# A change to a kernel

A Trainium2 kernel in raw Bass. Each change is traced through the code before it is run; then its result is given, and at the end why.

## The inputs

From the reference program:

~~~python
kernel_name = 'mk_adj_resnorm_d2_adj_r2_7dd7e8'
~~~

The reference program's inputs, by name, type and shape:

~~~text
x: float32 [64, 128, 128]
adj: float32 [64, 128, 128]
nodemask: float32 [64, 128]
L0_gnn_W1: float32 [5, 128, 256]
L0_gnn_b1: float32 [5, 256]
L0_gnn_W2: float32 [5, 256, 128]
L0_gnn_b2: float32 [5, 128]
L0_gnn_fusion_w: float32 [5]
L1_gnn_weight: float32 [5, 128, 128]
L1_gnn_w_ih: float32 [384, 128]
L1_gnn_w_hh: float32 [384, 128]
L1_gnn_b_ih: float32 [384]
L1_gnn_b_hh: float32 [384]
~~~

## The kernel

This version passes the check below. Parts that the changes do not touch are left out, as marked.

~~~python
import concourse.bass as bass
from concourse import mybir
from contextlib import ExitStack
B, N, D = 64, 128, 128
GROUPS = [list(range(25)), [0, 1, 2, 3, 4, 5, 6, 7, 8], [0, 9, 10, 11, 12, 13, 14],
          [6, 7, 8, 12, 13, 14], [3, 4, 5, 9, 10, 11]]
NG = len(GROUPS)
FN = 25
NP = 32
PACK = 128 // NP
HID = 256
HC = HID // 128
LAYERS = 5
GATES = 3 * D
EPS = 1e-5
CB = 16
CHUNKS = B // CB
SB = 4
SLOTS = CB // SB
COLS = SB * N
WINDOWS = LAYERS * SLOTS * CHUNKS
PER = LAYERS * SLOTS
TILES = [(0, 4, b) for b in range(0, CB, 4)] + [(1, 8, 0), (1, 8, 8)] + [(g, 16, 0) for g in (2, 3, 4)]
NT = len(TILES)
ROWS = [len(GROUPS[g]) * k for g, k, _ in TILES]
TA = [t for t in range(NT) if TILES[t][0] == 0]
TB = [t for t in range(NT) if TILES[t][0] != 0]
OFF = {}
# ... lines 29 to 33 left out
COLS_A, COLS_B = sum(ROWS[t] for t in TA), sum(ROWS[t] for t in TB)
def runs(nodes):
    out = []
    for i, v in enumerate(nodes):
        if out and v == out[-1][1] + out[-1][2]:
            out[-1][2] += 1
        else:
            out.append([i, v, 1])
    return [tuple(r) for r in out]
def visit_of(k):
    return (k // PER) * SLOTS + k % SLOTS
def layer_of(k):
    return (k % PER) // SLOTS
class Window:
    def __init__(self, k):
        self.k, self.sg, self.i, self.l, self.slot = k, k // PER, k % PER, layer_of(k), k % SLOTS
        self.prev, self.old = (k - 1) % SLOTS, (k - 2) % SLOTS
        self.turn = None if k < 1 else "step" if layer_of(k - 1) < LAYERS - 1 else "leave"
        self.out = None if k < 2 else "step" if layer_of(k - 2) < LAYERS - 1 else "leave"
        coming = visit_of(k + 2) if k + 2 < WINDOWS else B // SB
        self.enter = coming if layer_of(k + 2) == 0 and coming < B // SB else None
        self.feed = self.out == "step" or self.enter is not None
        self.left = visit_of(k - 2) if self.out == "leave" else None
        self.turned = None if self.out != "step" else (k - 2) // PER * (PER - SLOTS) + (k - 2) % PER
class Plan:
    Y, HA, HB, SA, SB, OA, OB, GATHER, BACK, REST = 3, 4, 5, 6, 7, 7, 8, 9, 10, (12, 13)
    ROWS = 17
    DEGREES, POWER, SCALED, SPREAD = 8, 10, 11, 12
    ONES = {2: 0, 5: 1, 11: 2, 13: 3}
    STATS1 = {11: 0, 14: 1, 15: 2, 16: 3}
    APPLY1 = {12: [(0, 0)], 13: [(0, 1)], 15: [(1, 0)], 16: [(1, 1), (2, 0)], 17: [(2, 1), (3, 0)], 18: [(3, 1)]}
    STATS2 = {3: 0, 4: 1, 6: 2, 7: 3}
    APPLY2 = {4: [(0, 0)], 5: [(0, 1)], 6: [(1, 0)], 7: [(1, 1)], 9: [(2, 0), (2, 1)], 10: [(3, 0)], 11: [(3, 1)]}
HALVES = (range(SB // 2), range(SB // 2, SB))
EVERY = range(SB)
def made(k):
    return k + 2 if k % PER == SLOTS - 1 else k if k % PER == SLOTS else k + 1
def first_window(visit):
    return visit // SLOTS * PER + visit % SLOTS
def coming_in(k):
    return ALL_WINDOWS[k].enter if 2 <= k < WINDOWS else None
def next_chunk(w):
    return w.sg + 1 if w.sg + 1 < CHUNKS else None
def stats1(w):
    c = next_chunk(w)
    return None if c is None or w.i not in Plan.STATS1 else c * SLOTS + Plan.STATS1[w.i]
def apply1(w):
    c = w.sg if w.i < 2 else w.sg + 1
    return [] if c == 0 or c >= CHUNKS else [(c * SLOTS + j, HALVES[h]) for j, h in Plan.APPLY1.get(w.i, [])]
def stats2(w):
    return None if w.sg == 0 or w.i not in Plan.STATS2 else (w.sg - 1) * SLOTS + Plan.STATS2[w.i]
def apply2(w):
    return [] if w.sg == 0 else [((w.sg - 1) * SLOTS + j, HALVES[h]) for j, h in Plan.APPLY2.get(w.i, [])]
ALL_WINDOWS = [Window(k) for k in range(WINDOWS)]
def build(nc, x, adj, nodemask, W1, b1, W2, b2, fusion_w, weight, w_ih, w_hh, b_ih, b_hh, out):
    f32, f32r = mybir.dt.float32, mybir.dt.float32r
    ALU, ACT, AX = mybir.AluOpType, mybir.ActivationFunctionType, mybir.AxisListType
    ctx = ExitStack()
    with ctx:
        ctx.enter_context(nc.allow_non_contiguous_dma(reason="small rows of the adjacency"))
        def sb(name, shape, dt=f32):
            return ctx.enter_context(nc.sbuf_tensor(name, shape, dt))
        def sem(name):
            return ctx.enter_context(nc.semaphore(name))
        xn = sb("xn", [128, B, D])
        an = sb("an", [128, B + 1, N], f32r)
        raw = sb("raw", [128, CB, N])
        hT = sb("hT", [128, SLOTS, COLS])
        hhi = sb("hhi", [128, SLOTS, COLS], f32r)
        hlo = sb("hlo", [128, SLOTS, COLS], f32r)
        nat = sb("nat", [128, SB, D])
        er = sb("er", [128, 2, 2, SB, D], f32r)
        ghi = sb("ghi", [128, 2, COLS], f32r)
        glo = sb("glo", [128, 2, COLS], f32r)
        rg = sb("rg", [128, 2, COLS])
        zg = sb("zg", [128, 2, COLS])
        cg = sb("cg", [128, 2, COLS])
# ... lines 111 to 113 left out
        wf = sb("wf", [128, LAYERS, 2, GATES], f32r)
# ... lines 115 to 157 left out
        kept = s2[:].rearrange("p (l q) d -> p l (q d)", l=3)
# ... lines 159 to 162 left out
        P = [ctx.enter_context(nc.psum_tensor(f"p{i}", [128, 512], f32)) for i in range(5)]
        PGL = ctx.enter_context(nc.psum_tensor("pgl", [128, 2 * 512], f32))
        P += [PGL[:, 0:512], PGL[:, 512:1024]]
        P.append(ctx.enter_context(nc.psum_tensor("p7", [128, 512], f32)))
        PR, PH, PZ, PI, PT, PG, PL, PM = P
        both = PGL[:].rearrange("p (q o n) -> p q o n", q=SB, o=2)
        SUMS, STATE = both[:, :, 0, :], both[:, :, 1, :]
        def by_graph(ap):
            return ap.rearrange("p (q n) -> p q n", q=SB)
        WF_BANKS = (3, 4, 6, 0, 3)
        ALONE = dict(adj=(P[0], P[2]), y=(P[5], P[4]), ha=(P[0], P[2]), hb=(P[5], P[3]), s=(P[4], P[1], P[0]),
                     o=(P[2], P[5]))
        BACK0 = (P[4], P[1], P[7], P[2])
        SHARED = dict(adj=(PL, PM), y=(PL, PM), ha=(PL, PM), hb=(PL, PM), s=(PL, PM, PL), o=(PM, PL), f=PM)
        def banks(c):
            return SHARED if c else ALONE
        def b1c(g, c):
            return biasc[:, g * HC + c:g * HC + c + 1]
        BI = NG * HC + NG
# ... lines 182 to 188 left out
        wit_ok, wlt_ok, table_ok, sub_ok, f0_ps, x0_ok, a0_ok, kept_ok = map(sem, (
            "wit_ok", "wlt_ok", "table_ok", "sub_ok", "f0_ps", "x0_ok", "a0_ok", "kept_ok"))
        ident_ok, ac_zero, dve_c, pool_c, exp_ok = map(sem, ("ident_ok", "ac_zero", "dve_c", "pool_c", "exp_ok"))
        prep_t, prep_a, prep_f, prep_hi, prep_lo, fw_ok, b_ok = map(sem, (
            "prep_t", "prep_a", "prep_f", "prep_hi", "prep_lo", "fw_ok", "b_ok"))
        prep_c, deg_ok, pow_ok, am_ok, bda_ok, bdb_ok = map(sem, ("prep_c", "deg_ok", "pow_ok", "am_ok", "bda_ok", "bdb_ok"))
        t_ps, y_ps, h_ps, s_ps, o_ps, f_ps = map(sem, ("t_ps", "y_ps", "h_ps", "s_ps", "o_ps", "f_ps"))
        na_ok, nb_ok, ya_ok, yb_ok, ha_ok, hb0_ok, hb1_ok, sa_ok, sb_ok, oa_ok, ob_ok, x_ok, a_ok = map(sem, (
            "na_ok", "nb_ok", "ya_ok", "yb_ok", "ha_ok", "hb0_ok", "hb1_ok", "sa_ok", "sb_ok", "oa_ok", "ob_ok", "x_ok", "a_ok"))
        r_ps, i_ps, z_ps, T_ps, X_ps, F_ps, G_ps = map(sem, ("r_ps", "i_ps", "z_ps", "T_ps", "X_ps", "F_ps", "G_ps"))
        r_ok, z_ok, n_ok, t1_ok, c_ok, d_ok, e_ok, h_ok = map(sem, ("r_ok", "z_ok", "n_ok", "t1_ok", "c_ok", "d_ok", "e_ok", "h_ok"))
        hi_ok, lo_ok, nat_ok, ghi_ok, glo_ok = map(sem, ("hi_ok", "lo_ok", "nat_ok", "ghi_ok", "glo_ok"))
        bn1, ln1_st, ln1_rs, ln1_ok, sum_ok, bn2, ln2_st, ln2_rs, ln2_ok, out_ok = map(sem, (
            "bn1", "ln1_st", "ln1_rs", "ln1_ok", "sum_ok", "bn2", "ln2_st", "ln2_rs", "ln2_ok", "out_ok"))
        ehi_ok, ehi_act, elo_ok, raw_in = sem("ehi_ok"), sem("ehi_act"), sem("elo_ok"), sem("raw_in")
        gathered, dev1, dev2, ln1_dve, ln1_pool, hT_ok, ln2_dve = map(sem, (
            "gathered", "dev1", "dev2", "ln1_dve", "ln1_pool", "hT_ok", "ln2_dve"))
        eps_ok, sd_ok = sem("eps_ok"), sem("sd_ok")
        inv_ok, last_rs, ln2_pool = sem("inv_ok"), sem("last_rs"), sem("ln2_pool")
        block = ctx.enter_context(nc.Block())
        def tile_rows(dram, c, t):
            g, k, b0 = TILES[t]
            for i, v, n in runs(GROUPS[g]):
                yield i * k, n * k, dram[c * CB + b0:c * CB + b0 + k, v:v + n, :].rearrange("k n d -> n k d")
        def load_adj_rows(eng, c, tiles, done):
            for t in tiles:
                for r0, n, src in tile_rows(adj, c, t):
                    eng.dma_start(ac[r0:r0 + n, c, t, :], src[:, :, 0:FN]).then_inc(done, 16)
        def load_x_rows(eng, c, tiles, done):
            for t in tiles:
                for r0, n, src in tile_rows(x, c, t):
                    eng.dma_start(xt[r0:r0 + n, t, :], src).then_inc(done, 16)
        def load_half(eng, dst, src, b, done, at=None):
            at = b if at is None else at
            eng.dma_start(dst[:, at:at + CB // 2, :], src[b:b + CB // 2, :, :].rearrange("b n d -> n b d")).then_inc(done, 16)
        def store_half(eng, half):
            b = B - SB + half * (SB // 2)
            eng.dma_start(out[b:b + SB // 2, :, :].rearrange("b n d -> n b d"), xn[:, b:b + SB // 2, :]).then_inc(out_ok, 16)
        def load_chunk(eng, c):
            for b in (c * CB, c * CB + CB // 2):
                load_half(eng, xn, x, b, xa_in)
        def load_graphs(eng, c):
            for at in (0, CB // 2):
                load_half(eng, raw, adj, c * CB + at, raw_in, at)
        def group_cols(g):
            mine = [t for t in TB if TILES[t][0] == g]
            return OFF[mine[0]], OFF[mine[-1]] + ROWS[mine[-1]]
        def n_runs(tiles):
            return sum(len(runs(GROUPS[TILES[t][0]])) for t in tiles)
        SP_ADJ, ACT_ADJ, POOL_ADJ = TB[0:2] + TB[3:4] + TA[0:1], TB[2:3] + TA[1:2], TB[4:5] + TA[2:4]
        SP_ADJ1, POOL_ADJ1 = TA, TB
        XT_SP, XT_POOL = TB[0:3], TB[3:5]
        def gather_parts():
            rows_ = fused[:].rearrange("p (b n) -> p b n", n=NP)
            def cols(g):
                a, b = group_cols(g)
                return part[:, a:b]
            yield 1, 0, (rows_[:, :, 0:9].rearrange("p (t k) n -> p t k n", t=2),
                         cols(1).rearrange("p (t n k) -> p t k n", t=2, n=9))
            yield 2, 0, (rows_[:, :, 9:15], cols(2)[:, CB:].rearrange("p (n k) -> p k n", k=CB))
            yield 2, 1, (rows_[:, :, 0:1], cols(2)[:, 0:CB].rearrange("p (n k) -> p k n", k=CB))
            for g in (3, 4):
                v = GROUPS[g][0]
                yield g, 2, (rows_[:, :, v:v + 12].rearrange("p k (s n) -> p s n k", s=2)[:, :, 0:3, :],
                             cols(g).rearrange("p (s n k) -> p s n k", s=2, n=3))
        ADDS = 5
# ... lines 255 to 276 left out
            def leave(visit):
                sp.wait_ge(ln2_ok, visit + 1)
                b = visit * SB
                sp.dma_start(out[b:b + SB, :, :].rearrange("b n d -> n b d"), xn[:, b:b + SB, :]).then_inc(out_ok, 16)
# ... lines 281 to 295 left out
        def counter(eng, signal):
            n = [0]
            def link(ins):
                n[0] += 1
                ins.then_inc(signal, 1)
                eng.wait_ge(signal, n[0])
            return link
        @block.gpsimd
        def _(pool):
# ... lines 305 to 316 left out
            def power(c):
                pool.wait_ge(deg_ok, c + 1)
                for some in (slice(len(TA), NT), slice(0, len(TA))) if c == 0 else (slice(0, NT),):
                    nc.gpsimd.tensor_tensor(dinv[:, c, some], safe[:, some], minus_half[:, some], ALU.pow).then_inc(pow_ok, 1)
            def spread(c):
                pool.wait_ge(am_ok, c + 1)
                if c:
# ... lines 324 to 326 left out
                    nc.gpsimd.tensor_tensor(d, a_t.unsqueeze(3).to_broadcast([ROWS[0], 4, FN, 4]),
                                            ksel[4][0:ROWS[0], :].unsqueeze(1).unsqueeze(1).to_broadcast([ROWS[0], 4, FN, 4]),
                                            ALU.mult).then_inc(bda_ok, 1)
                for t0, nt, pieces in ((4, 2, [(0, 0, 1, 9)]), (6, 1, [(0, 0, 1, 1), (1, 9, 1, 6)]),
                                       (7, 1, [(0, 6, 2, 3)]), (8, 1, [(0, 3, 2, 3)])):
# ... lines 332 to 341 left out
            def ones(visit):
                if visit < SLOTS:
                    pool.wait_ge(a0_in[visit // 2], 16)
                else:
                    pool.wait_ge(raw_in, 32 * (visit // SLOTS))
                ab = an[:, visit * SB:(visit + 1) * SB, :]
                nc.gpsimd.tensor_scalar(ab, raw[:, visit % SLOTS * SB:(visit % SLOTS + 1) * SB, :], 0.0, 0.0, ALU.is_equal, ALU.is_equal).then_inc(a_ok, 1)
            def gather(c):
                pool.wait_ge(oa_ok, c + 1)
                for g, done, (into, these) in gather_parts():
                    pool.wait_ge(ob_ok, (NG - 1) * c + g)
                    if done:
                        pool.wait_ge(gathered, ADDS * c + done)
                    nc.gpsimd.tensor_tensor(into, into, these, ALU.add).then_inc(gathered, 1)
            def low_rows(k):
                visit = ALL_WINDOWS[k].enter
                half = 2 * (visit // SLOTS - 1) + visit % 2 + 1
                pool.wait_ge(ehi_ok if visit % SLOTS < 2 else ehi_act, half)
                pool.wait_ge(G_ps, k + 1)
                nc.gpsimd.tensor_tensor(er[:, visit % 2, 1], xn[:, visit * SB:(visit + 1) * SB, :], er[:, visit % 2, 0],
                                        ALU.subtract).then_inc(elo_ok, 1)
            def norm1(visit):
                o = visit % SLOTS
                pool.wait_ge(ln1_rs, visit + 1)
                for q in HALVES[1]:
                    xq = xn[:, visit * SB + q, :]
                    last = nc.gpsimd.tensor_scalar(xq, xq, rs1[:, o, q:q + 1], nm1[:, o, q:q + 1], ALU.mult, ALU.add)
                last.then_inc(ln1_pool, 1)
            def deviation(ag, rs, nm, done, visit):
                nc.gpsimd.tensor_scalar(rs, ag[:, :, 1], EPS, 1.0, ALU.add, ALU.mult).then_inc(done, 1)
                nc.gpsimd.tensor_scalar(nm, ag[:, :, 0], -1.0, 0.0, ALU.mult, ALU.add).then_inc(done, 1)
                pool.wait_ge(done, 3 * visit + 1)
                nc.gpsimd.tensor_tensor(rs, rs, minus_half[:, 0:SB], ALU.pow).then_inc(done, 1)
                pool.wait_ge(done, 3 * visit + 3)
                return nc.gpsimd.tensor_tensor(nm, nm, rs, ALU.mult)
            def deviation1(visit):
                pool.wait_ge(ln1_st, visit + 1)
                o = visit % SLOTS
                deviation(ag1[:, o], rs1[:, o], nm1[:, o], dev1, visit).then_inc(ln1_rs, 1)
            def deviation2(visit):
                pool.wait_ge(ln2_st, visit + 1)
                o = visit % SLOTS
                deviation(ag2[:, o], rs2[:, o], nm2[:, o], dev2, visit).then_inc(ln2_rs, 1)
# ... lines 385 to 400 left out
            for w in ALL_WINDOWS:
# ... lines 402 to 408 left out
                pool.wait_ge(n_ok, w.k + 1)
                nc.gpsimd.tensor_tensor(dg[:, w.k % 2, :], hT[:, w.slot, :], ng[:, w.k % 2, :], ALU.subtract).then_inc(d_ok, 1)
                if w.k == 0:
                    deviation1(3)
# ... lines 413 to 435 left out
        def _(act):
# ... lines 437 to 439 left out
            act.dma_start(wl, weight.rearrange("l c e -> c l e")).then_inc(wl_in, 16)
            act.dma_start(whr, w_hh.rearrange("(c e) d -> e c d", c=3)).then_inc(whr_in, 16)
            def load_rows(r0, src):
                act.dma_start(rows[r0:r0 + src.shape[0], :], src).then_inc(w_in, 16)
            def high_weights(l):
                act.wait_ge(prep_f, l + 1)
                nc.scalar.copy(wf[:, l, 0, :], P[WF_BANKS[l]][:, 0:GATES]).then_inc(prep_hi, 1)
                if l >= 2:
                    nc.scalar.copy(kept[:, l - 2, :], P[WF_BANKS[l]][:, 0:GATES]).then_inc(kept_ok, 1)
            def adjacency(c):
                act.wait_ge(t_ps, 2 * c + 1)
                bank = banks(c)["adj"][0]
                for t in TA:
                    r, o = ROWS[t], OFF[t]
                    nc.scalar.activation(na[0:r, o:o + r], bank[0:r, o:o + r], ACT.Identity,
                                         scale=dinv[0:r, c, t:t + 1]).then_inc(na_ok, 1)
            def neighbours(c):
                act.wait_ge(y_ps, 2 * c + 1)
                nc.scalar.copy(ya[:], banks(c)["y"][0][:, 0:COLS_A]).then_inc(ya_ok, 1)
            def hidden_a(c):
                for h in range(HC):
                    act.wait_ge(h_ps, 4 * c + 1 + h)
                    nc.scalar.activation(ha[:, h, :], banks(c)["ha"][h][:, 0:COLS_A], ACT.Relu, bias=b1c(0, h)).then_inc(ha_ok, 1)
            def hidden_b1(c):
                act.wait_ge(h_ps, 4 * c + 4)
                for g in range(1, NG):
                    a, b = group_cols(g)
                    last = nc.scalar.activation(hb[:, 1, a:b], banks(c)["hb"][1][:, a:b], ACT.Relu, bias=b1c(g, 1))
                last.then_inc(hb1_ok, 1)
            def second_a(c):
                act.wait_ge(s_ps, 3 * c + 1)
                if c == 1:
                    act.wait_ge(prep_lo, 6)
                nc.scalar.copy(s2[0:ROWS[0], 0:4, :],
                               banks(c)["s"][0][0:ROWS[0], :].rearrange("p (t d) -> p t d", t=4)).then_inc(sa_ok, 1)
            def output_a(c):
                act.wait_ge(o_ps, 2 * c + 1)
                nc.scalar.activation(fused[:].rearrange("p (t k n) -> p t k n", k=PACK, n=NP)[:, :, :, 0:FN],
                                     banks(c)["o"][0][:, 0:COLS_A].rearrange("p (t n k) -> p t k n", t=4, n=FN),
                                     ACT.Relu, bias=fb2[:, 0:1], scale=fw[:, 0:1]).then_inc(oa_ok, 1)
            def output_b(c):
                act.wait_ge(o_ps, 2 * c + 2)
                for g in range(1, NG):
                    a, b = group_cols(g)
                    nc.scalar.activation(part[:, a:b], banks(c)["o"][1][:, a:b], ACT.Relu, bias=fb2[:, g:g + 1],
                                         scale=fw[:, g:g + 1]).then_inc(ob_ok, 1)
            def norm1(visit, some=EVERY):
                o = visit % SLOTS
                if 0 in some:
                    act.wait_ge(ln1_rs, visit + 1)
                for q in some:
                    xq = xn[:, visit * SB + q, :]
                    last = nc.scalar.activation(xq, xq, ACT.Identity, bias=nm1[:, o, q:q + 1], scale=rs1[:, o, q:q + 1])
                if SB - 1 in some or visit < SLOTS:
                    last.then_inc(ln1_ok, 1)
            def norm2(visit, some=EVERY):
                o = visit % SLOTS
                if visit == B // SB - 1:
                    act.wait_ge(last_rs, 1)
                elif 0 in some:
                    act.wait_ge(ln2_rs, visit + 1)
                for q in some:
                    yq = xn[:, visit * SB + q, :]
                    last = nc.scalar.activation(yq, yq, ACT.Identity, bias=nm2[:, o, q:q + 1], scale=rs2[:, o, q:q + 1])
                if SB - 1 in some or visit >= B // SB - 2:
                    last.then_inc(ln2_ok, 1)
# ... lines 506 to 521 left out
            act.wait_ge(prep_t, 4)
            nc.scalar.copy(biasc[:], P[3][:, 128:128 + NG * HC + NG + 6]).then_inc(prep_a, 1)
            act.wait_ge(prep_t, 3)
            nc.scalar.copy(wh[:, 0, :], P[1][:, 0:GATES]).then_inc(prep_hi, 1)
            act.wait_ge(prep_a, 1)
            hidden_a(0)
# ... lines 528 to 534 left out
            high_weights(4)
            nc.scalar.copy(maskc[:], P[3][:, GATES:GATES + B]).then_inc(prep_a, 1)
            def high_state(visit, bank):
                if visit < SLOTS:
                    act.wait_ge(X_ps, visit + 1)
                    nc.scalar.copy(hhi[:, visit % SLOTS, :], bank[:]).then_inc(hi_ok, 1)
                else:
                    act.wait_ge(glo_ok, first_window(visit) + 1)
                    nc.scalar.copy(by_graph(hhi[:, visit % SLOTS, :]), STATE).then_inc(hi_ok, 1)
            def state(visit, bank):
                if visit < SLOTS:
                    act.wait_ge(lo_ok, visit + 1)
                    nc.scalar.copy(hT[:, visit % SLOTS, :], bank[:]).then_inc(hT_ok, 1)
                else:
                    act.wait_ge(lo_ok, first_window(visit) + 1)
                    nc.scalar.copy(by_graph(hT[:, visit % SLOTS, :]), STATE).then_inc(hT_ok, 1)
            def high_rows(visit):
                act.wait_ge(ln1_ok, visit + 1)
                nc.scalar.copy(er[:, visit % 2, 0], xn[:, visit * SB:(visit + 1) * SB, :]).then_inc(ehi_act, 1)
            def aggregated(m, bank):
                act.wait_ge(G_ps, m + 1)
                if coming_in(m - 2) is None:
                    nc.scalar.copy(ghi[:, m % 2, :], bank[:]).then_inc(ghi_ok, 1)
                else:
                    nc.scalar.copy(by_graph(ghi[:, m % 2, :]), SUMS).then_inc(ghi_ok, 1)
            norm1(0, HALVES[0])
            high_state(0, PL)
            norm1(1, HALVES[0])
            aggregated(0, PG)
            state(0, PL)
            high_state(1, PM)
            for w in ALL_WINDOWS:
# ... lines 567 to 585 left out
                    high_state(coming_in(k - 1), None)
                    if coming_in(k - 1) % SLOTS < 2:
                        high_rows(coming_in(k - 1) + 2)
                    state(coming_in(k - 1), None)
                if w.out == "step":
                    act.wait_ge(T_ps, w.turned + 1)
                    nc.scalar.copy(nat[:], PT[:].rearrange("p (b d) -> p b d", b=SB)).then_inc(nat_ok, 1)
                if k == 1:
                    high_state(2, PL)
                act.wait_ge(r_ps, k + 1)
                nc.scalar.activation(rg[:, p, :], PR[:], ACT.Sigmoid, bias=gb[:, 0:1]).then_inc(r_ok, 1)
                for visit, some in apply1(w):
                    norm1(visit, some)
# ... lines 599 to 620 left out
                if w.turn == "step":
                    act.wait_ge(h_ok, k)
                    nc.scalar.copy(hhi[:, w.prev, :], hT[:, w.prev, :]).then_inc(hi_ok, 1)
            final = B // SB - 1
            norm2(final - 3)
# ... lines 626 to 635 left out
        def _(dve):
            link = counter(dve, dve_c)
            TT, TS, STT = nc.vector.tensor_tensor, nc.vector.tensor_scalar, nc.vector.scalar_tensor_tensor
# ... lines 639 to 651 left out
            def degrees(c):
                if c:
                    dve.wait_ge(bda_ok, len(TA) + c - 1)
                    dve.wait_ge(bdb_ok, 4 * c)
                if c == 0:
                    dve.wait_ge(ac_in[c], 16 * n_runs(SP_ADJ))
                    dve.wait_ge(ac_act_in, 16 * n_runs(ACT_ADJ))
                    dve.wait_ge(ac_pool_in[c], 16 * n_runs(POOL_ADJ))
                elif c == 1:
                    dve.wait_ge(ac_in[c], 16 * n_runs(SP_ADJ1))
                    dve.wait_ge(ac_pool_in[c], 16 * n_runs(POOL_ADJ1))
                else:
                    dve.wait_ge(ac_in[c], 16 * n_runs(range(NT)))
                flat = am[:].rearrange("p t m -> p (t m)")
                TT(flat, ac[:, c].rearrange("p t m -> p (t m)"), member[:].rearrange("p t m -> p (t m)"),
                   ALU.mult).then_inc(prep_c, 1)
                dve.wait_ge(prep_c, 5 * c - (c > 0) + 1)
                TT(flat, flat, unit[:].rearrange("p t m -> p (t m)"), ALU.add).then_inc(prep_c, 1)
                dve.wait_ge(prep_c, 5 * c - (c > 0) + 2)
                nc.vector.reduce_sum(deg[:], am[:], AX.X).then_inc(prep_c, 1)
                dve.wait_ge(prep_c, 5 * c - (c > 0) + 3)
                STT(safe[:], deg[:], 0.0, deg[:], ALU.is_equal, ALU.add).then_inc(deg_ok, 1)
                TS(zero[:], deg[:], 0.0, None, ALU.not_equal).then_inc(prep_c, 1)
            def scaled(c):
                dve.wait_ge(pow_ok, c + 2)
                dve.wait_ge(prep_c, 5 * c - (c > 0) + 4)
                TT(dinv[:, c, :], dinv[:, c, :], zero[:], ALU.mult).then_inc(prep_c, 1)
                dve.wait_ge(prep_c, 5 * c - (c > 0) + 5)
                TT(am[:], am[:], dinv[:, c, :].unsqueeze(2).to_broadcast(am[:].shape), ALU.mult).then_inc(am_ok, 1)
            def scaled_part(tiles):
                part_ = slice(tiles[0], tiles[-1] + 1)
                dve.wait_ge(pow_ok, 1 if tiles is TB else 2)
                dve.wait_ge(prep_c, 4)
                link(TT(dinv[:, 0, part_], dinv[:, 0, part_], zero[:, part_], ALU.mult))
                if tiles is TB:
                    TT(am[:, part_, :], am[:, part_, :], dinv[:, 0, part_].unsqueeze(2).to_broadcast(am[:, part_, :].shape),
                       ALU.mult).then_inc(am_ok, 1)
            def spread(t):
                k, r, o = TILES[t][1], ROWS[t], OFF[t]
                STT(bda[0:r, o:o + r].rearrange("p (m k) -> p m k", k=k),
                    am[0:r, t, :].unsqueeze(2).to_broadcast([r, FN, k]), dinv[0:r, 0, t:t + 1],
                    ksel[k][0:r, :].unsqueeze(1).to_broadcast([r, FN, k]), ALU.mult, ALU.mult).then_inc(bda_ok, 1)
            def adjacency(c):
                dve.wait_ge(t_ps, 2 * c + 2)
                for t in TB:
                    r, o = ROWS[t], OFF[t]
                    TS(nb[0:r, o:o + r], banks(c)["adj"][1][0:r, o:o + r], dinv[0:r, c, t:t + 1], None,
                       ALU.mult).then_inc(nb_ok, 1)
            def neighbours(c):
                dve.wait_ge(y_ps, 2 * c + 2)
                nc.vector.tensor_copy(yb[:], banks(c)["y"][1][:, 0:COLS_B]).then_inc(yb_ok, 1)
            def hidden_b0(c):
                dve.wait_ge(h_ps, 4 * c + 3)
                for g in range(1, NG):
                    a, b = group_cols(g)
                    last = TS(hb[:, 0, a:b], banks(c)["hb"][0][:, a:b], b1c(g, 0), 0.0, ALU.add, ALU.max)
                last.then_inc(hb0_ok, 1)
            def second_b1(c):
                dve.wait_ge(s_ps, 3 * c + 2)
                nc.vector.tensor_copy(s2[0:ROWS[4], 4:6, :], banks(c)["s"][1][0:ROWS[4], 0:256].rearrange("p (t d) -> p t d", t=2)).then_inc(sb_ok, 1)
            def second_b2(c):
                dve.wait_ge(s_ps, 3 * c + 3)
                bank = banks(c)["s"][2]
                nc.vector.tensor_copy(s2[0:ROWS[6], 6, :], bank[0:ROWS[6], 0:128])
                nc.vector.tensor_copy(s2[0:ROWS[7], 7:9, :], bank[0:ROWS[7], 128:384].rearrange("p (t d) -> p t d", t=2)).then_inc(sb_ok, 1)
            def gather(c):
                dve.wait_ge(oa_ok, c + 1)
                for g, done, (into, these) in gather_parts():
                    dve.wait_ge(ob_ok, (NG - 1) * c + g)
                    if done:
                        dve.wait_ge(gathered, ADDS * c + done)
                    TT(into, into, these, ALU.add).then_inc(gathered, 1)
            def add_visit(visit):
                dve.wait_ge(x0_in[visit // 2], 16)
                dve.wait_ge(f0_ps, visit + 1)
                xv = xn[0:FN, visit * SB:(visit + 1) * SB, :].rearrange("p b d -> p (b d)")
                TT(xv, xv, BACK0[visit][0:FN, :], ALU.add).then_inc(x0_ok, 1)
            def ones(visit):
                dve.wait_ge(a0_in[visit // 2], 16)
                ab = an[:, visit * SB:(visit + 1) * SB, :]
                TS(ab, raw[:, visit * SB:(visit + 1) * SB, :], 0.0, 0.0, ALU.is_equal, ALU.is_equal).then_inc(a0_ok, 1)
            def add(c, first, some=range(PACK)):
                dve.wait_ge(xa_in, 32 * c)
                dve.wait_ge(f_ps, c)
                lo, hi = (0, 1) if first else (1, CB // PACK)
                xc = xn[0:FN, c * CB:(c + 1) * CB, :].rearrange("p (t k) d -> p t k d", k=PACK)
                for q in some:
                    rows_q = banks(c)["f"][q * NP:q * NP + FN, :].rearrange("p (t d) -> p t d", d=D)
                    TT(xc[:, lo:hi, q, :], xc[:, lo:hi, q, :], rows_q[:, lo:hi, :], ALU.add).then_inc(x_ok, 1)
            def norm1(visit):
                o = visit % SLOTS
                if visit < SLOTS:
                    dve.wait_ge(x0_ok, visit + 1)
                else:
                    dve.wait_ge(x_ok, 2 * PACK * (visit // SLOTS - 1) + (PACK if visit % SLOTS == 0 else 2 * PACK))
                for q in EVERY:
                    last = nc.vector.bn_stats(st1[:, o, q, :], xn[:, visit * SB + q, :])
                last.then_inc(bn1, 1)
                dve.wait_ge(bn1, visit + 1)
                for q in EVERY:
                    last = nc.vector.bn_aggr(ag1[:, o, q, :], st1[:, o, q, :])
                last.then_inc(ln1_st, 1)
            def low_weights(l):
                if l < 2:
                    dve.wait_ge(prep_hi, l + 1)
                    product = P[WF_BANKS[l]][:, 0:GATES]
                else:
                    dve.wait_ge(prep_hi, l + 2)
                    dve.wait_ge(kept_ok, l - 1)
                    product = kept[:, l - 2, :]
                TT(wf[:, l, 1, :], product, wf[:, l, 0, :], ALU.subtract).then_inc(prep_lo, 1)
            def half_norm1(visit, some):
                o = visit % SLOTS
                dve.wait_ge(ln1_rs, visit + 1)
                for q in some:
                    xq = xn[:, visit * SB + q, :]
                    last = TS(xq, xq, rs1[:, o, q:q + 1], nm1[:, o, q:q + 1], ALU.mult, ALU.add)
                last.then_inc(ln1_dve, 1)
            def lo_state(m, source=None):
                dve.wait_ge(hi_ok, made(m))
                TT(hlo[:, m % SLOTS, :], hT[:, m % SLOTS, :] if source is None else source[:], hhi[:, m % SLOTS, :],
                   ALU.subtract).then_inc(lo_ok, 1)
            def lo_neighbours(m, bank):
                dve.wait_ge(ghi_ok, m + 1)
                if coming_in(m - 2) is None:
                    TT(glo[:, m % 2, :], bank[:], ghi[:, m % 2, :], ALU.subtract).then_inc(glo_ok, 1)
                else:
                    TT(by_graph(glo[:, m % 2, :]), SUMS, by_graph(ghi[:, m % 2, :]), ALU.subtract).then_inc(glo_ok, 1)
            def lo_entering(m):
                dve.wait_ge(hi_ok, made(m))
                TT(by_graph(hlo[:, m % SLOTS, :]), STATE, by_graph(hhi[:, m % SLOTS, :]), ALU.subtract).then_inc(lo_ok, 1)
            def high_rows(visit):
                dve.wait_ge(ln1_ok, visit + 1)
                dve.wait_ge(G_ps, first_window(visit) - 2)
                nc.vector.tensor_copy(er[:, visit % 2, 0], xn[:, visit * SB:(visit + 1) * SB, :]).then_inc(ehi_ok, 1)
            def end_step(k, s):
                p = (k - 1) % 2
                dve.wait_ge(d_ok, k)
                TT(dg[:, p, :], zg[:, p, :], dg[:, p, :], ALU.mult).then_inc(e_ok, 1)
                dve.wait_ge(e_ok, k)
                TT(hT[:, s, :], ng[:, p, :], dg[:, p, :], ALU.add).then_inc(h_ok, 1)
            def leave(visit, bank):
                dve.wait_ge(F_ps, visit + 1)
                for q in EVERY:
                    b = visit * SB + q
                    last = STT(xn[:, b, :], bank[:, q * D:(q + 1) * D], maskc[:, b:b + 1], xn[:, b, :], ALU.mult, ALU.add)
                last.then_inc(sum_ok, 1)
            def norm2(visit):
                o = visit % SLOTS
                dve.wait_ge(sum_ok, visit + 1)
                for q in EVERY:
                    last = nc.vector.bn_stats(st2[:, o, q, :], xn[:, visit * SB + q, :])
                last.then_inc(bn2, 1)
                dve.wait_ge(bn2, visit + 1)
                for q in EVERY:
                    last = nc.vector.bn_aggr(ag2[:, o, q, :], st2[:, o, q, :])
                last.then_inc(ln2_st, 1)
# ... lines 809 to 849 left out
            for w in ALL_WINDOWS:
# ... lines 851 to 874 left out
                if stats2(w) is not None:
                    norm2(stats2(w))
                if w.sg + 2 < CHUNKS and w.i == Plan.DEGREES:
                    degrees(w.sg + 2)
                if k and ALL_WINDOWS[k - 1].turn == "step":
                    lo_state(k + 2)
                dve.wait_ge(r_ok, k + 1)
                STT(cg[:, p, :], PH[:], bhn, rg[:, p, :], ALU.add, ALU.mult).then_inc(t1_ok, 1)
                dve.wait_ge(i_ps, k + 1)
                dve.wait_ge(t1_ok, k + 1)
                TT(cg[:, p, :], cg[:, p, :], PI[:], ALU.add).then_inc(c_ok, 1)
                if w.turn:
                    end_step(k, w.prev)
# ... lines 888 to 915 left out
            dve.wait_ge(inv_ok, 1)
            STT(nm2[:, o, :], ag2[:, o, :, 0], -1.0, rs2[:, o, :], ALU.mult, ALU.mult).then_inc(last_rs, 1)
            dve.wait_ge(last_rs, 1)
            for q in HALVES[1]:
# ... lines 920 to 923 left out
        def _(pe):
            MM, TR = nc.tensor.matmul, nc.tensor.transpose
            pe.wait_ge(ident_ok, 1)
            def fused_weights(l):
                MM(P[WF_BANKS[l]][:, 0:GATES], wlt[:, l, :], wit, start=True, stop=True).then_inc(prep_f, 1)
            def turn_adjacency(c, t):
                half, bd, bank = (0, bda, banks(c)["adj"][0]) if t in TA else (1, bdb, banks(c)["adj"][1])
                r, o = ROWS[t], OFF[t]
                return TR(bank[0:r, o:o + r], bd[0:r, o:o + r], ident[0:r, 0:r])
            def adjacency(c):
                pe.wait_ge(bda_ok, len(TA) + c)
                for t in TA:
                    last = turn_adjacency(c, t)
                last.then_inc(t_ps, 1)
                pe.wait_ge(bdb_ok, 4 * c + 4)
                for t in TB:
                    last = turn_adjacency(c, t)
                last.then_inc(t_ps, 1)
# ... lines 942 to 976 left out
            def hidden_a(c):
                pe.wait_ge(ya_ok, c + 1)
                if c:
                    pe.wait_ge(yb_ok, c + 1)
                for h in range(HC):
                    MM(banks(c)["ha"][h][:, 0:COLS_A], w1[:, 0, h * 128:(h + 1) * 128], ya[:], start=True, stop=True).then_inc(h_ps, 1)
            def hidden_b(c):
                pe.wait_ge(yb_ok, c + 1)
                for h in range(HC):
                    if c:
                        pe.wait_ge(ha_ok, HC * c + h + 1)
                    for g in range(1, NG):
                        a, b = group_cols(g)
                        last = MM(banks(c)["hb"][h][:, a:b], w1[:, g, h * 128:(h + 1) * 128], yb[:, a:b], start=True, stop=True)
                    last.then_inc(h_ps, 1)
            def times_w2(tiles, hid, bank):
                for i, t in enumerate(tiles):
                    g, r, o = TILES[t][0], ROWS[t], OFF[t]
                    for h in range(HC):
                        last = MM(bank[0:r, i * D:(i + 1) * D], hid[:, h, o:o + r], w2[:, g, h, :],
                                  start=(h == 0), stop=(h == HC - 1))
                last.then_inc(s_ps, 1)
            def second_a(c):
                pe.wait_ge(ha_ok, HC * (c + 1))
                if c:
                    pe.wait_ge(hb0_ok, c + 1)
                times_w2(TA, ha, banks(c)["s"][0])
            def second_b1(c):
                pe.wait_ge(hb0_ok, c + 1)
                pe.wait_ge(hb1_ok, c + 1)
                times_w2(TB[0:2], hb, banks(c)["s"][1])
            def second_b2(c):
                if c:
                    pe.wait_ge(sa_ok, c + 1)
                times_w2(TB[2:5], hb, banks(c)["s"][2])
            def output_a(c):
                pe.wait_ge(sa_ok, c + 1)
                if c:
                    pe.wait_ge(sb_ok, 2 * c + 1)
                for t in TA:
                    r, o = ROWS[t], OFF[t]
                    last = MM(banks(c)["o"][0][:, o:o + r], s2[0:r, t, :], na[0:r, o:o + r], start=True, stop=True)
                last.then_inc(o_ps, 1)
            def output_b(c):
                pe.wait_ge(sb_ok, 2 * c + 2)
                for t in TB:
                    r, o = ROWS[t], OFF[t]
                    last = MM(banks(c)["o"][1][:, o:o + r], s2[0:r, t, :], nb[0:r, o:o + r], start=True, stop=True)
                last.then_inc(o_ps, 1)
            def back(c):
                pe.wait_ge(gathered, ADDS * (c + 1))
                for t in range(CB // PACK):
                    last = TR(banks(c)["f"][:, t * D:(t + 1) * D], fused[:, t * 128:(t + 1) * 128], ident[:])
                last.then_inc(f_ps, 1)
            def stay_warm(n, bank):
                for _ in range(n):
                    TR(bank[:, 0:128], ident[:], ident[:])
            def back_visit(visit):
                for q in range(SB):
                    b = visit * SB + q
                    last = TR(BACK0[visit][0:FN, q * D:(q + 1) * D], fused[:, b * NP:b * NP + FN], ident[:])
                last.then_inc(f0_ps, 1)
# ... lines 1039 to 1084 left out
            def turn(bank, src):
                for q in range(SB):
                    last = TR(bank[:, q * 128:(q + 1) * 128], src(q), ident[:])
                return last
            def aggregate(m, bank, src):
                b = visit_of(m) * SB
                for q in range(SB):
                    last = MM(bank[:, q * N:(q + 1) * N], src(q), an[:, b + q, :].bitcast(f32), start=True, stop=True)
                last.then_inc(G_ps, 1)
            def enter_and_aggregate(k):
                visit = ALL_WINDOWS[k].enter
                for q in range(SB):
                    b = visit * SB + q
                    moving = an[:, b:B + 1:B - b, :]
                    MM(both[:, q], er[:, visit % 2, 0, q, :], moving, start=True, stop=False)
                    last = MM(both[:, q], er[:, visit % 2, 1, q, :], moving, start=False, stop=True)
                last.then_inc(G_ps, 1)
            def product(bank, w, g, xhi, xlo, start, stop):
                cols = slice(g * D, (g + 1) * D)
                MM(bank[:], w[:, 0, cols], xhi, start=start, stop=False)
                MM(bank[:], w[:, 0, cols], xlo, start=False, stop=False)
                return MM(bank[:], w[:, 1, cols], xhi, start=False, stop=stop)
            def entering(visit):
                return lambda q: xn[:, visit * SB + q, :]
            def enter(visit, bank):
                pe.wait_ge(ln1_ok, visit + 1)
                if visit in (1, 2, 3):
                    pe.wait_ge(ln1_pool, visit)
                if visit == 0:
                    pe.wait_ge(ln1_dve, 1)
                turn(bank, entering(visit)).then_inc(X_ps, 1)
            pe.wait_ge(kept_ok, 1)
            enter(0, PL)
            pe.wait_ge(a0_ok, 1)
            aggregate(0, PG, entering(0))
            for w in ALL_WINDOWS:
# ... lines 1121 to 1123 left out
                if w.i % SLOTS == 0 and 2 <= w.l and w.sg == 0:
                    pe.wait_ge(prep_lo, w.l + 2)
                if k == 0:
                    pe.wait_ge(kept_ok, 3)
                    pe.wait_ge(x0_ok, SLOTS)
                    gates = ((PR, 0), (PH, 2), (PZ, 1))
# ... lines 1130 to 1165 left out
                if k == 3:
                    pe.wait_ge(glo_ok, 4)
                if w.out:
                    pe.wait_ge(h_ok, k - 1)
                    if k >= 3 and layer_of(k - 3) == LAYERS - 1:
                        pe.wait_ge(sum_ok, visit_of(k - 3) + 1)
                    turn(PT, lambda q: hT[:, w.old, q * 128:(q + 1) * 128]).then_inc(T_ps if w.out == "step" else F_ps, 1)
                if c is not None and w.i == Plan.Y:
                    neighbours(c)
                pe.wait_ge(ghi_ok, k + 1)
                pe.wait_ge(glo_ok, k + 1)
                xhi, xlo = ghi[:, k % 2, :], glo[:, k % 2, :]
                wl_now = wf[:, w.l]
                product(PR, wl_now, 0, xhi, xlo, False, True).then_inc(r_ps, 1)
                if k:
                    pe.wait_ge(c_ok, k)
                product(PI, wl_now, 2, xhi, xlo, True, True).then_inc(i_ps, 1)
                product(PZ, wl_now, 1, xhi, xlo, False, True).then_inc(z_ps, 1)
                if k == 0:
                    pe.wait_ge(a0_ok, 2)
                    aggregate(1, PT, entering(1))
                if k == 1:
                    pe.wait_ge(glo_ok, 1)
                    pe.wait_ge(a_ok, 1)
                    aggregate(2, PG, entering(2))
                if k == 2:
                    pe.wait_ge(nat_ok, 1)
                    pe.wait_ge(a_ok, 2)
                    aggregate(3, PT, entering(3))
                if w.feed and k >= 2:
                    pe.wait_ge(glo_ok, 3 if k == 2 else k + 2)
                    if coming_in(k - 1) is not None:
                        pe.wait_ge(lo_ok, k + 2)
                        pe.wait_ge(hT_ok, coming_in(k - 1) + 1)
                    if w.enter is not None:
                        pe.wait_ge(a_ok, w.enter - 1)
                        pe.wait_ge(elo_ok, w.enter - SLOTS + 1)
                        pe.wait_ge(ob_ok, (NG - 1) * (w.enter // SLOTS + 1))
                        pe.wait_ge(hT_ok, w.enter)
                        enter_and_aggregate(k)
                    else:
                        pe.wait_ge(nat_ok, w.turned + 1)
                        aggregate(k + 2, PG, lambda q: nat[:, q, :])
                if c is not None and w.i == Plan.Y - 1:
                    pe.wait_ge(hT_ok, SLOTS * c)
                    pe.wait_ge(lo_ok, k + 2)
                    if c > 1:
                        pe.wait_ge(x_ok, 2 * PACK * (c - 1))
                    adjacency(c)
            for k, bank in ((WINDOWS - 2, PT), (WINDOWS - 1, PL)):
                pe.wait_ge(h_ok, k + 1)
                if bank is PT:
                    pe.wait_ge(sum_ok, visit_of(k - 1) + 1)
                turn(bank, lambda q: hT[:, k % SLOTS, q * 128:(q + 1) * 128]).then_inc(F_ps, 1)
_INS = ["x", "adj", "nodemask", "L0_gnn_W1", "L0_gnn_b1", "L0_gnn_W2", "L0_gnn_b2", "L0_gnn_fusion_w",
        "L1_gnn_weight", "L1_gnn_w_ih", "L1_gnn_w_hh", "L1_gnn_b_ih", "L1_gnn_b_hh"]
def kernel(**inputs):
# ... lines 1223 to 1228 left out
    for name in _INS:
        a = _np.ascontiguousarray(inputs[name])
        arrays[f"in_{name}_dram"] = a
        args.append(nc.dram_tensor(f"in_{name}_dram", a.shape, _mybir.dt.from_np(a.dtype), kind="ExternalInput").ap())
    args.append(nc.dram_tensor("out_0_dram", (B, N, D), _mybir.dt.float32, kind="ExternalOutput").ap())
# ... lines 1234 to 1237 left out
~~~

## The check

Each version is built for the chip and then run in the instruction-level simulator with its race detector on. The run must end, and the outputs must be finite and agree with the reference within bounds. A version can fail by a data race, a semaphore race, a deadlock, NaN or inf, wrong values, a read of memory that it has not written, or a refusal by the build. The simulator fills memory that was never written with NaN and refuses most reads of bytes that still belong to an earlier tile.

## Change 1, to the kernel above

~~~diff
--- before.py
+++ after.py
@@ -64,6 +64,9 @@
     APPLY1 = {12: [(0, 0)], 13: [(0, 1)], 15: [(1, 0)], 16: [(1, 1), (2, 0)], 17: [(2, 1), (3, 0)], 18: [(3, 1)]}
     STATS2 = {3: 0, 4: 1, 6: 2, 7: 3}
     APPLY2 = {4: [(0, 0)], 5: [(0, 1)], 6: [(1, 0)], 7: [(1, 1)], 9: [(2, 0), (2, 1)], 10: [(3, 0)], 11: [(3, 1)]}
+SCALE = 4096.0
+EDGE = 2.0
+WEIGHT = 1.0 / (SCALE * EDGE)
 HALVES = (range(SB // 2), range(SB // 2, SB))
 EVERY = range(SB)
 def made(k):
@@ -86,7 +89,7 @@
     return [] if w.sg == 0 else [((w.sg - 1) * SLOTS + j, HALVES[h]) for j, h in Plan.APPLY2.get(w.i, [])]
 ALL_WINDOWS = [Window(k) for k in range(WINDOWS)]
 def build(nc, x, adj, nodemask, W1, b1, W2, b2, fusion_w, weight, w_ih, w_hh, b_ih, b_hh, out):
-    f32, f32r = mybir.dt.float32, mybir.dt.float32r
+    f32, f32r, f16 = mybir.dt.float32, mybir.dt.float32r, mybir.dt.float16
     ALU, ACT, AX = mybir.AluOpType, mybir.ActivationFunctionType, mybir.AxisListType
     ctx = ExitStack()
     with ctx:
@@ -101,7 +104,8 @@
         hT = sb("hT", [128, SLOTS, COLS])
         hhi = sb("hhi", [128, SLOTS, COLS], f32r)
         hlo = sb("hlo", [128, SLOTS, COLS], f32r)
-        nat = sb("nat", [128, SB, D])
+        nhi = sb("nhi", [128, SB, D], f32r)
+        nlo = sb("nlo", [128, SB, D], f16)
         er = sb("er", [128, 2, 2, SB, D], f32r)
         ghi = sb("ghi", [128, 2, COLS], f32r)
         glo = sb("glo", [128, 2, COLS], f32r)
@@ -200,6 +204,7 @@
         hi_ok, lo_ok, nat_ok, ghi_ok, glo_ok = map(sem, ("hi_ok", "lo_ok", "nat_ok", "ghi_ok", "glo_ok"))
         bn1, ln1_st, ln1_rs, ln1_ok, sum_ok, bn2, ln2_st, ln2_rs, ln2_ok, out_ok = map(sem, (
             "bn1", "ln1_st", "ln1_rs", "ln1_ok", "sum_ok", "bn2", "ln2_st", "ln2_rs", "ln2_ok", "out_ok"))
+        nlo_ok = sem("nlo_ok")
         ehi_ok, ehi_act, elo_ok, raw_in = sem("ehi_ok"), sem("ehi_act"), sem("elo_ok"), sem("raw_in")
         gathered, dev1, dev2, ln1_dve, ln1_pool, hT_ok, ln2_dve = map(sem, (
             "gathered", "dev1", "dev2", "ln1_dve", "ln1_pool", "hT_ok", "ln2_dve"))
@@ -345,7 +350,7 @@
                 else:
                     pool.wait_ge(raw_in, 32 * (visit // SLOTS))
                 ab = an[:, visit * SB:(visit + 1) * SB, :]
-                nc.gpsimd.tensor_scalar(ab, raw[:, visit % SLOTS * SB:(visit % SLOTS + 1) * SB, :], 0.0, 0.0, ALU.is_equal, ALU.is_equal).then_inc(a_ok, 1)
+                nc.gpsimd.tensor_scalar(ab, raw[:, visit % SLOTS * SB:(visit % SLOTS + 1) * SB, :], 0.0, EDGE, ALU.not_equal, ALU.mult).then_inc(a_ok, 1)
             def gather(c):
                 pool.wait_ge(oa_ok, c + 1)
                 for g, done, (into, these) in gather_parts():
@@ -443,9 +448,9 @@
                 act.dma_start(rows[r0:r0 + src.shape[0], :], src).then_inc(w_in, 16)
             def high_weights(l):
                 act.wait_ge(prep_f, l + 1)
-                nc.scalar.copy(wf[:, l, 0, :], P[WF_BANKS[l]][:, 0:GATES]).then_inc(prep_hi, 1)
+                nc.scalar.activation(wf[:, l, 0, :], P[WF_BANKS[l]][:, 0:GATES], ACT.Copy, scale=WEIGHT).then_inc(prep_hi, 1)
                 if l >= 2:
-                    nc.scalar.copy(kept[:, l - 2, :], P[WF_BANKS[l]][:, 0:GATES]).then_inc(kept_ok, 1)
+                    nc.scalar.activation(kept[:, l - 2, :], P[WF_BANKS[l]][:, 0:GATES], ACT.Copy, scale=WEIGHT).then_inc(kept_ok, 1)
             def adjacency(c):
                 act.wait_ge(t_ps, 2 * c + 1)
                 bank = banks(c)["adj"][0]
@@ -553,10 +558,12 @@
                 nc.scalar.copy(er[:, visit % 2, 0], xn[:, visit * SB:(visit + 1) * SB, :]).then_inc(ehi_act, 1)
             def aggregated(m, bank):
                 act.wait_ge(G_ps, m + 1)
-                if coming_in(m - 2) is None:
+                if coming_in(m - 2) is not None:
+                    nc.scalar.activation(by_graph(ghi[:, m % 2, :]), SUMS, ACT.Copy, scale=SCALE).then_inc(ghi_ok, 1)
+                elif m < SLOTS:
+                    nc.scalar.activation(ghi[:, m % 2, :], bank[:], ACT.Copy, scale=SCALE).then_inc(ghi_ok, 1)
+                else:
                     nc.scalar.copy(ghi[:, m % 2, :], bank[:]).then_inc(ghi_ok, 1)
-                else:
-                    nc.scalar.copy(by_graph(ghi[:, m % 2, :]), SUMS).then_inc(ghi_ok, 1)
             norm1(0, HALVES[0])
             high_state(0, PL)
             norm1(1, HALVES[0])
@@ -589,7 +596,8 @@
                     state(coming_in(k - 1), None)
                 if w.out == "step":
                     act.wait_ge(T_ps, w.turned + 1)
-                    nc.scalar.copy(nat[:], PT[:].rearrange("p (b d) -> p b d", b=SB)).then_inc(nat_ok, 1)
+                    nc.scalar.activation(nhi[:], PT[:].rearrange("p (b d) -> p b d", b=SB), ACT.Copy,
+                                         scale=SCALE).then_inc(nat_ok, 1)
                 if k == 1:
                     high_state(2, PL)
                 act.wait_ge(r_ps, k + 1)
@@ -729,7 +737,7 @@
             def ones(visit):
                 dve.wait_ge(a0_in[visit // 2], 16)
                 ab = an[:, visit * SB:(visit + 1) * SB, :]
-                TS(ab, raw[:, visit * SB:(visit + 1) * SB, :], 0.0, 0.0, ALU.is_equal, ALU.is_equal).then_inc(a0_ok, 1)
+                TS(ab, raw[:, visit * SB:(visit + 1) * SB, :], 0.0, EDGE, ALU.not_equal, ALU.mult).then_inc(a0_ok, 1)
             def add(c, first, some=range(PACK)):
                 dve.wait_ge(xa_in, 32 * c)
                 dve.wait_ge(f_ps, c)
@@ -754,12 +762,12 @@
             def low_weights(l):
                 if l < 2:
                     dve.wait_ge(prep_hi, l + 1)
-                    product = P[WF_BANKS[l]][:, 0:GATES]
+                    STT(wf[:, l, 1, :], P[WF_BANKS[l]][:, 0:GATES], WEIGHT, wf[:, l, 0, :], ALU.mult,
+                        ALU.subtract).then_inc(prep_lo, 1)
                 else:
                     dve.wait_ge(prep_hi, l + 2)
                     dve.wait_ge(kept_ok, l - 1)
-                    product = kept[:, l - 2, :]
-                TT(wf[:, l, 1, :], product, wf[:, l, 0, :], ALU.subtract).then_inc(prep_lo, 1)
+                    TT(wf[:, l, 1, :], kept[:, l - 2, :], wf[:, l, 0, :], ALU.subtract).then_inc(prep_lo, 1)
             def half_norm1(visit, some):
                 o = visit % SLOTS
                 dve.wait_ge(ln1_rs, visit + 1)
@@ -773,10 +781,13 @@
                    ALU.subtract).then_inc(lo_ok, 1)
             def lo_neighbours(m, bank):
                 dve.wait_ge(ghi_ok, m + 1)
-                if coming_in(m - 2) is None:
+                if coming_in(m - 2) is not None:
+                    STT(by_graph(glo[:, m % 2, :]), SUMS, SCALE, by_graph(ghi[:, m % 2, :]), ALU.mult,
+                        ALU.subtract).then_inc(glo_ok, 1)
+                elif m < SLOTS:
+                    STT(glo[:, m % 2, :], bank[:], SCALE, ghi[:, m % 2, :], ALU.mult, ALU.subtract).then_inc(glo_ok, 1)
+                else:
                     TT(glo[:, m % 2, :], bank[:], ghi[:, m % 2, :], ALU.subtract).then_inc(glo_ok, 1)
-                else:
-                    TT(by_graph(glo[:, m % 2, :]), SUMS, by_graph(ghi[:, m % 2, :]), ALU.subtract).then_inc(glo_ok, 1)
             def lo_entering(m):
                 dve.wait_ge(hi_ok, made(m))
                 TT(by_graph(hlo[:, m % SLOTS, :]), STATE, by_graph(hhi[:, m % SLOTS, :]), ALU.subtract).then_inc(lo_ok, 1)
@@ -878,6 +889,10 @@
                     degrees(w.sg + 2)
                 if k and ALL_WINDOWS[k - 1].turn == "step":
                     lo_state(k + 2)
+                if w.out == "step":
+                    dve.wait_ge(nat_ok, w.turned + 1)
+                    STT(nlo[:], PT[:].rearrange("p (b d) -> p b d", b=SB), SCALE, nhi[:], ALU.mult,
+                        ALU.subtract).then_inc(nlo_ok, 1)
                 dve.wait_ge(r_ok, k + 1)
                 STT(cg[:, p, :], PH[:], bhn, rg[:, p, :], ALU.add, ALU.mult).then_inc(t1_ok, 1)
                 dve.wait_ge(i_ps, k + 1)
@@ -1104,6 +1119,13 @@
                 MM(bank[:], w[:, 0, cols], xhi, start=start, stop=False)
                 MM(bank[:], w[:, 0, cols], xlo, start=False, stop=False)
                 return MM(bank[:], w[:, 1, cols], xhi, start=False, stop=stop)
+            def aggregate_rows(m, bank):
+                b = visit_of(m) * SB
+                edges = an[:].rearrange("p b n -> p (b n)").bitcast(f16).rearrange("p (b n o) -> p b n o", b=B + 1, o=2)
+                for q in range(SB):
+                    MM(bank[:, q * N:(q + 1) * N], nhi[:, q, :], an[:, b + q, :], start=True, stop=False)
+                    last = MM(bank[:, q * N:(q + 1) * N], nlo[:, q, :], edges[:, b + q, :, 1], start=False, stop=True)
+                last.then_inc(G_ps, 1)
             def entering(visit):
                 return lambda q: xn[:, visit * SB + q, :]
             def enter(visit, bank):
@@ -1205,7 +1227,8 @@
                         enter_and_aggregate(k)
                     else:
                         pe.wait_ge(nat_ok, w.turned + 1)
-                        aggregate(k + 2, PG, lambda q: nat[:, q, :])
+                        pe.wait_ge(nlo_ok, w.turned + 1)
+                        aggregate_rows(k + 2, PG)
                 if c is not None and w.i == Plan.Y - 1:
                     pe.wait_ge(hT_ok, SLOTS * c)
                     pe.wait_ge(lo_ok, k + 2)
~~~

### Trace

1. The diff, hunk by hunk.
 - Constants SCALE=4096, EDGE=2, WEIGHT=1/8192.
 - dtype f16 is added.
 - `nat` (2048 B) becomes `nhi` f32r (2048 B) and `nlo` f16 (1024 B).
 - New semaphore `nlo_ok`.
 - Pool `ones`: `an` holds 2.0 at edges.
 - ACT `high_weights`: `wf` hi and `kept` are scaled by WEIGHT.
 - ACT `aggregated`: three branches into `ghi`.
 - ACT window loop: `nhi` from PT with SCALE, incrementing `nat_ok`.
 - DVE `ones`: 2.0 at edges.
 - DVE `low_weights`: `wf` lo is scaled.
 - DVE `lo_neighbours`: three branches into `glo`.
 - DVE window loop: `nlo` from PT and `nhi`, incrementing `nlo_ok`.
 - PE: `aggregate_rows`, with an f32r matmul then an f16 matmul per graph.
 - PE: an added wait on `nlo_ok` before it.

2. Scale of the products. For m<4, `aggregate(m, ...)` multiplies unscaled `xn` by 2A, so the bank holds 2·sum, and both `aggregated` and `lo_neighbours` multiply by 4096: 8192·sum. For entering visits SUMS is 2·sum, scaled likewise. For other m≥4 the bank is (4096·h)(2A), already 8192·sum, and is copied plainly. Weights carry 1/8192. All three branches agree. STATE uses row B of `an`, which `ones` never writes since it ends at visit*SB+SB ≤ 64; its scale is untouched.

3. Edge values. The old `is_equal 0, is_equal 0` gives 1 for nonzero; the new `not_equal 0, mult 2` gives 2 for nonzero, 0 for zero. Does the f16 view read the right number? fp32 2.0 is 0x40000000; its high half 0x4000 is fp16 2.0, and index `o=1` is the high half in low-byte-first storage. Zero stays zero. The view has (65·128·2) halves, split as b=65, n=128, o=2. That closes correctly.

4. Range of `nlo`. A state of magnitude 5 becomes 20480, and the rounding remainder of `nhi` is at most a few units, far under the fp16 limit 65504. The f16 remainder keeps about 11 bits. No inf arises here.

5. Operand legality. The second matmul pairs f16 `nlo` with f16 edges, the first f32r with f32r; both write fp32 PSUM. Each DVE STT has one PSUM tensor (PT, bank, SUMS or P[WF_BANKS]) and one SBUF tensor, inside the Trainium skill's PSUM rule of at most one PSUM tensor input for VectorE. Pool touches only SBUF. SBUF growth is 1 KiB, which is small.

6. Accumulation flags. Per q, `start=True` on the f32r matmul, then `start=False` on the same 128 columns. The next q's start clears the bank's bits, but the earlier q is already complete, so no partial sum is lost.

7. Writers before readers. At k=2, `w.out` is "step" (layer_of(0)=0) and `turned`=0. ACT waits T_ps≥1, writes `nhi`, nat_ok=1. DVE waits nat_ok≥1, writes `nlo`, nlo_ok=1. PE waits both before `aggregate_rows(4, PG)`. Does a cycle arise? DVE's wait sits before its r_ok wait, and ACT's nhi write sits before ACT's r_ps wait; T_ps is incremented before PE's products. Nothing there needs a later DVE result, so no deadlock is visible.

8. Reuse of `nhi` and `nlo`. At k=3 ACT waits T_ps≥2, and that turn is issued after `aggregate_rows(4, PG)`. The Trainium skill states that matmuls start and complete in program order, so the matmul reads of `nhi` and `nlo` are finished by T_ps=2. DVE follows through nat_ok≥2. Closed.

9. PT now has a second reader, DVE, later than ACT's. Which PE writes to PT follow it? In a middle window, k=10: turn(PT), then `pe.wait_ge(nlo_ok, w.turned + 1)` comes before `aggregate_rows(12, PG)`, hence before the turn of k=11. At k=18, `enter` is set, but layer_of(16)=4 makes out "leave", so no `nlo` is read there; k=17 waited for its own. In the last group each step window has feed true and enter None, so the same wait applies.

10. The special write at k=2 remains: `pe.wait_ge(nat_ok, 1)`, `pe.wait_ge(a_ok, 2)`, `aggregate(3, PT, entering(3))`. This overwrites all 512 columns of PT. It stands before the `if w.feed` block that holds the `nlo_ok` wait. Does anything else order DVE's read first?
 - nat_ok=1 is raised by ACT and releases both DVE's STT and PE's write.
 - a_ok counts Pool's `ones` only.
 - The waits between turn(PT) and the write are ghi_ok≥3, glo_ok≥3 and c_ok≥2. c_ok=2 belongs to DVE's window 1.
 - glo_ok=3 comes from lo_neighbours(2). PE's r product of window 2 needs it; DVE's r_ok≥3 wait needs that product. Nothing on DVE lies between the `nlo` STT and that r_ok wait, so glo_ok=3 cannot come after the STT without stopping the kernel; it comes before it.
 So no increment met by PE at that point follows the STT.

11. The left-out PE lines 1130 to 1165 lie before turn(PT), while the `nlo` read needs T_ps=1 from that turn; they cannot order it. After the turn all PE lines of window 2 are printed.

12. Consequence at k=2: DVE reads PT on 128 partitions while PE may write aggregate(3) into the same bank. In the Trainium skill's PSUM page, TensorE writing beside a VectorE access on one bank and quadrant is a collision, and semaphores must guard by bank. Even without simultaneous cycles, DVE could take neighbour sums in place of h, and `nlo` would be wrong. The order is missing on every schedule.

13. Weighing. Scaling, f16 view, space, buffer reuse and wait counts close. The fault found is the unguarded PT overwrite in window 2, an unordered read and write that a race detector should report before values are compared. Wrong values are only a possible companion. The forecast is a data race on PT between DVE's `nlo` STT and PE's `aggregate(3, PT, ...)`.

Verdict before the run: it fails with a data race (chance of passing: 5 in 100).

### Result

The version was refused by the build.

~~~text
AssertionError: tensor_scalar on nc.gpsimd: op0=not_equal and op1=mult must each be one of bypass, add, subtract, mult, max, min, is_equal, is_gt, is_ge, is_le, is_lt, the Pool engine's TENSOR_SCALAR op set (neuron-cc: NCC_IXCG966 "Instruction engine check failed (Pool)"; a bit-vector op pair is a Vector-engine-only form there, NCC_IBIR766). not_equal and the bit-vector ops run on nc.vector.tensor_scalar; divide, pow, mod and abs_max on neither engine's tensor_scalar
  line 1257, in kernel: build(nc, *args)
  line 308, in build: @block.gpsimd
  line 398, in _: ones(2)
  line 353, in ones: nc.gpsimd.tensor_scalar(ab, raw[:, visit % SLOTS * SB:(visit % SLOTS + 1) * SB, :], 0.0, EDGE, ALU.not_equal, ALU.mult).then_inc(a_ok, 1)
~~~

## Trying a fix

The build refuses `op0=not_equal` on `nc.gpsimd`: in the traceback, `ones(2)` at line 398 reaches Pool's `tensor_scalar` at line 353, rewritten by the change. `not_equal` is outside the Pool set printed in the message; the same pair in DVE's `ones` is allowed. A repair that keeps the f16 view and `WEIGHT` must supply 2.0 at every nonzero entry, negative ones included. After `is_equal`, one permitted op cannot map 1 to 0 and 0 to 2, and `is_gt` would assume nonnegative inputs. So the old double `is_equal` makes 0 or 1, and a second Pool instruction multiplies by `EDGE` after a semaphore wait. Step 10's race on PT was hidden behind this refusal: `aggregate(3, PT, ...)` lacks a wait on `nlo_ok`. It is mended too.

~~~diff
--- before.py
+++ after.py
@@ -205,5 +205,5 @@
         bn1, ln1_st, ln1_rs, ln1_ok, sum_ok, bn2, ln2_st, ln2_rs, ln2_ok, out_ok = map(sem, (
             "bn1", "ln1_st", "ln1_rs", "ln1_ok", "sum_ok", "bn2", "ln2_st", "ln2_rs", "ln2_ok", "out_ok"))
-        nlo_ok = sem("nlo_ok")
+        nlo_ok, edge_ok = sem("nlo_ok"), sem("edge_ok")
         ehi_ok, ehi_act, elo_ok, raw_in = sem("ehi_ok"), sem("ehi_act"), sem("elo_ok"), sem("raw_in")
         gathered, dev1, dev2, ln1_dve, ln1_pool, hT_ok, ln2_dve = map(sem, (
@@ -351,5 +351,7 @@
                     pool.wait_ge(raw_in, 32 * (visit // SLOTS))
                 ab = an[:, visit * SB:(visit + 1) * SB, :]
-                nc.gpsimd.tensor_scalar(ab, raw[:, visit % SLOTS * SB:(visit % SLOTS + 1) * SB, :], 0.0, EDGE, ALU.not_equal, ALU.mult).then_inc(a_ok, 1)
+                nc.gpsimd.tensor_scalar(ab, raw[:, visit % SLOTS * SB:(visit % SLOTS + 1) * SB, :], 0.0, 0.0, ALU.is_equal, ALU.is_equal).then_inc(edge_ok, 1)
+                pool.wait_ge(edge_ok, visit - 1)
+                nc.gpsimd.tensor_scalar(ab, ab, EDGE, 0.0, ALU.mult, ALU.add).then_inc(a_ok, 1)
             def gather(c):
                 pool.wait_ge(oa_ok, c + 1)
@@ -1213,4 +1215,5 @@
                 if k == 2:
                     pe.wait_ge(nat_ok, 1)
+                    pe.wait_ge(nlo_ok, 1)
                     pe.wait_ge(a_ok, 2)
                     aggregate(3, PT, entering(3))
~~~

Both Pool instructions now use permitted ops, and `a_ok` rises only after the 2.0 values are written. Pool visits start at 2, so `visit - 1` counts its own increments. In window 2, DVE's `nlo` read precedes its r_ok wait, and printed lines show no need for `aggregate(3, PT, ...)` first, so the new PE wait should end. Risks are the f16 view of an f32r tensor, SBUF space and left-out DVE lines. A pass is more likely than not. Chance of passing: 77 in 100.

The patched version passed the check.

The run confirms that the two-instruction `ones` builds and that the patched version passes; it was not run on a chip. The patch cures the fault and keeps the 2.0 edges and the f16 view. It adds one Pool instruction to each visit that Pool's `ones` handles, and it gives up the overlap of DVE's `nlo` read with `aggregate(3, PT, ...)`. The count `visit - 1` presumes left-out calls in visit order, each made once. The added PE wait was not tested alone.

## Why change 1 failed

Each op of a `tensor_scalar` on `nc.gpsimd` must be in Pool's own set, a rule that comes from the builder. The earlier pair in `ones`, `is_equal` twice, kept to it; `not_equal` is outside the set, while `mult` is in it.

The second fault has the rule of step 12: in window 2, PE may overwrite PT only after both of its readers. Before the change ACT was the only reader of that turn in the printed lines, and `nat_ok` covered it. No run showed this race.

On a chip. The build refuses this version, so no program exists and nothing reaches a chip.

The trace in hindsight. Step 5 was titled operand legality, but for Pool it checked only memory: "Pool touches only SBUF". Step 3 worked out the values of `not_equal` and `mult` and did not ask whether Pool accepts both ops. The printed diff shows the move from `ALU.is_equal, ALU.is_equal` to a new op pair on `nc.gpsimd`. The code alone does not state the permitted set; the builder's rule does.

The second fault, in steps 10 to 12, holds as far as the code is printed: at k=2 `aggregate(3, PT, entering(3))` waits for `nat_ok` and `a_ok` but not for DVE's `nlo` read of PT. The place of Pool's `ones(3)`, which would raise `a_ok` to 2, is in lines left out, so "The order is missing on every schedule" in step 12 says more than the printed code shows, and so does the last sentence of step 10. The patched version does not have it, because it adds `pe.wait_ge(nlo_ok, 1)` before that write. Step 13 ranked this race first, although a build refusal precedes any race report.

To carry over. When a change gives a `tensor_scalar` on `nc.gpsimd` a new op pair, check both ops against Pool's own set, since an op that `nc.vector` accepts may be refused there. When a PSUM bank gains a second reader, check that every later write to that bank, the special case in one window included, is ordered after the new reader, by a wait on it or through a chain of other waits.
